# A change to a kernel

A Trainium2 kernel in raw Bass. Each change is traced through the code before it is run; then its result is given, and at the end why.

## The inputs

From the reference program:

~~~python
kernel_name = 'mk_decoder_preln_d1_seqx_r4_104d21'
~~~

The reference program's inputs, by name, type and shape:

~~~text
x: float32 [8, 512, 256]
ctx_1024: float32 [8, 512, 256]
mask_BxSxS2_ik1: int32 [8, 512, 512]
L0_attn_ln_g: float32 [256]
L0_attn_ln_b: float32 [256]
L0_attn_w_qkvb: float32 [256, 1024]
L0_attn_b_qkvb: float32 [1024]
L0_attn_w_out: float32 [256, 256]
L0_attn_b_out: float32 [256]
L0_xattn_gamma: float32 [256]
L0_xattn_beta: float32 [256]
L0_ffn_ln_g: float32 [256]
L0_ffn_ln_b: float32 [256]
L0_ffn_w1: float32 [1024, 256]
L0_ffn_w2: float32 [256, 1024]
~~~

## The kernel

This version passes the check below. Parts that the changes do not touch are left out, as marked.

~~~python
import math
from contextlib import ExitStack
import numpy as np
import concourse.bass as bass
from concourse import mybir
F32 = mybir.dt.float32
BF16 = mybir.dt.bfloat16
I32 = mybir.dt.int32
ALU = mybir.AluOpType
ACT = mybir.ActivationFunctionType
AX = mybir.AxisListType
P = 128
B, S, D = 8, 512, 256
NH, HD = 16, 16
NW = S // P
NT = B * NW
DC = D // P
FF = 1024
FC = FF // P
# ... lines 20 to 24 left out
SEG = 128
# ... lines 26 to 28 left out
ROUND = 12582912.0
BITS = 31
BLOCK = (18, 17)
SAMPLES, SAMPLE, SAMPLE_EVERY = (5, 8), 96, (96, 256)
# ... lines 33 to 35 left out
NB = NT // 4
# ... lines 37 to 40 left out
X_GROUPS = [(0, 2), (2, 8), (8, 14), (14, NCK)]
# ... lines 42 to 49 left out
def by_step(first):
    at = {}
    for q in range(len(GROUPS)):
        for k, n in enumerate(n for n in range(NT) if GROUP_OF[n] == q):
            at.setdefault(first[q] + k // 2, []).append(n)
# ... lines 55 to 70 left out
class Chain:
    def __init__(self, engine, sem):
        self.engine, self.sem, self.k = engine, sem, 0
    def issue(self, instruction):
        self.k += 1
        instruction.then_inc(self.sem, 1)
        return self.k
    def need(self, place):
        self.engine.wait_ge(self.sem, place)
    def __call__(self, instruction):
        self.need(self.issue(instruction))
    def restart(self):
        self.engine.sem_clear(self.sem)
        self.k = 0
def decoder(nc, x, ctx, mask, ln_g, ln_b, w_qkvb, b_qkvb, w_out, b_out, x_gamma, x_beta,
# ... lines 86 to 91 left out
    with ExitStack() as stack:
        def sb(name, shape, dt=F32):
            return stack.enter_context(nc.sbuf_tensor(name, shape, dt))
        def sem(name):
            return stack.enter_context(nc.semaphore(name))
# ... lines 97 to 110 left out
        w1q = sb("w1q", [P, FC, D], BF16)
# ... lines 112 to 136 left out
        wraw = [arena[:, k * 2 * FF:(k + 1) * 2 * FF].rearrange("p (c n) -> p c n", c=(FC, DC)[k]) for k in range(2)]
# ... lines 138 to 169 left out
        gT = take(NT * FF)
        g = gT.rearrange("p (n f) -> p n f", n=NT)
# ... lines 172 to 190 left out
        cand = take_work(NT * FF // SEG * 8)
# ... lines 192 to 194 left out
        gq = [t.bitcast(BF16) for t in (cand, cand2)]
        hq = [take_work(FF // 2).bitcast(BF16) for _ in range(2)]
        hqT = [take_work(FF // 2).bitcast(BF16) for _ in range(2)]
        spare = take_work(NT * FF // SEG * 2)
        kept, ranks, ones_b = spare[:, 0:256], spare[:, 256:320], spare[:, 320:384].bitcast(BF16)
        edge_marks = cand2.bitcast(mybir.dt.uint8)
        marks = [edge_marks[:, 4096 + 256 * e:4352 + 256 * e] for e in range(3)]
        w1t = take_work(DC * FF // 2).bitcast(BF16).rearrange("p (c n) -> p c n", c=DC)
        spare_at = [384]
        def a_few(n, dt=F32):
            spare_at[0] += n
            assert spare_at[0] <= NT * FF // SEG * 2
            return spare[:, spare_at[0] - n:spare_at[0]].bitcast(dt)
        counts, steps, bounds, tops = a_few(EDGES), a_few(EDGES + 1), a_few(3), a_few(8)
        chosen = a_few(3 * EDGES).rearrange("p (a n) -> p a n", a=3)
        edge_i = a_few(EDGES + 1, I32)
        edge = edge_i.bitcast(F32)
        shares = a_few(2, BF16)
        places, low_places, in_order = a_few(8), a_few(8), a_few(8)[0:1, :]
        at_place = a_few(16)[0:1, :].rearrange("p (a n) -> p a n", a=2)
        wanted, outside, guess, guess_f, passed, place, upper, quarter0 = (a_few(1) for _ in range(8))
        lower = [a_few(1) for _ in range(2)]
        quarter = [a_few(3) for _ in range(2)]
        trial = [a_few(3) for _ in range(2)]
        two, two_g = a_few(2), a_few(2)
        base3, fits, row3 = a_few(3), a_few(3), a_few(3)
        guess_i = a_few(1, I32)
        small = sb("small", [P, 28])
        at[0] = 0
        def few(n, dt=F32, rows=P):
            at[0] += n
            return small[0:rows, at[0] - n:at[0]].bitcast(dt)
        v_i = few(1, I32)
        c_i = few(1, I32)
        bits = [few(1, I32) for _ in range(2)]
        next_i = few(1, I32)
        drop_i = few(1, I32)
        keep_i = few(1, I32)
        cnt = few(1)
        acc = few(1)
        acc2 = few(2)
        row2b = few(2, rows=1)
        flag2 = few(2, I32)
        top2 = few(2)
        row2 = few(2, rows=1)
        lowv = few(1)
        amax = few(1)
        sq_s = few(2)
        deq = few(2)
        flag = few(2, I32)
        ps = [stack.enter_context(nc.psum_tensor(f"ps{k}", [P, 512], F32)) for k in range(4)]
        psG = stack.enter_context(nc.psum_tensor("psG", [P, 1024], F32))
        psX = stack.enter_context(nc.psum_tensor("psX", [P, 512], F32))
# ... lines 248 to 254 stand in the diff
             "consts dve pool_own tern_ready tern_T tern_out abs_ready abs_sum "
             "stat_ready biases_ready factors_ready rounded bounded x_sums").split()]
        w_in, vec_in, vec_T, vec_ready, wo_in, wraw_in, const_in = (
            sem(n) for n in "w_in vec_in vec_T vec_ready wo_in wraw_in const_in".split())
        x_in = [sem(f"x_in{k}") for k in range(len(X_GROUPS))]
        xs_in = [sem(f"xs_in{k}") for k in range(4)]
        (u_done, ut_ready, pre1, pre2, prod1, prod2, sexp_dve, kt_ready, rn_ready, k_ready, c_ready, x_done) = [
            sem(n) for n in ("u_done ut_ready pre1 pre2 prod1 prod2 sexp_dve kt_ready rn_ready k_ready c_ready "
                             "x_done").split()]
        (sexp_act, upd_out, ust_ready, kexp_ready, att_out, kraw_ready, oT_ready, dq_ready, beta_ready, nT_ready, qe_ready,
         xn_ready, xr_ready) = [sem(n) for n in (
             "sexp_act upd_out ust_ready kexp_ready att_out kraw_ready oT_ready dq_ready beta_ready nT_ready qe_ready "
             "xn_ready xr_ready").split()]
        (s_mm, uT_mm, g1_mm, g2_mm, ret_mm, rn_T, att_mm, k_mm, q_mm, beta_mm, n_mm, o_mm, w_mm, xn_T) = [
            sem(n) for n in ("s_mm uT_mm g1_mm g2_mm ret_mm rn_T att_mm k_mm q_mm beta_mm n_mm o_mm w_mm "
                             "xn_T").split()]
        att_masked, xb_ready, seeded, half_masked, pool_chain = (sem(n) for n in "att_masked xb_ready seeded half_masked pool_chain".split())
        ctx_in = [sem(f"ctx_in{k}") for k in range(4)]
        (ctx_T, ctxT_ready, q_ready, q_T, qT_ready, logit_mm, logit_ready, prob_ready,
         prob_T, probT_ready, pv_ready, y_ready) = [sem(n) for n in (
             "ctx_T ctxT_ready q_ready q_T qT_ready logit_mm logit_ready prob_ready "
             "prob_T probT_ready pv_ready y_ready").split()]
        (hq_ready, hq_T, hqT_ready, up_mm, act_own, gabs,
# ... lines 278 to 284 stand in the diff
             "h_ready h_last habs_ready cand_taken").split()]
        found = sem("found")
        part = [sem(f"part{k}") for k in range(2)]
        whole = [sem(f"whole{k}") for k in range(2)]
        slow_part = [sem(f"slow_part{k}") for k in range(2)]
        slow_whole = [sem(f"slow_whole{k}") for k in range(2)]
        slow_own = [sem(f"slow_own{k}") for k in range(2)]
        scale_ready = [sem(f"scale_ready{k}") for k in range(2)]
        C = 2
        block = stack.enter_context(nc.Block())
        def query_bank(n):
            return psG[:, 0:D]
        def logit_bank(n):
# ... lines 298 to 303 stand in the diff
        def flat(ap):
            return ap.rearrange("p a n -> p (a n)")
        def turned_norms_bank(m):
            return psS if m < 2 else ps[1]
        def wraw_piece(p):
            return flat(wraw[p // 4])[:, p % 4 * 512:p % 4 * 512 + 512]
        def load_x(engine, k, b):
            first, last = X_GROUPS[k]
            rows = x[b:b + 1, first * CT:last * CT, :].rearrange("a (n t) d -> t (a n) d", t=CT)
            engine.dma_start(xc[b * CT:(b + 1) * CT, first:last, :], rows).then_inc(x_in[k], 16)
        @block.sync
        def _(sp):
            for b in range(B // 2):
                load_x(sp, 0, b)
            for c in range(DC):
                sp.dma_start(wq_s[:, c, :], w_qkvb[c * P:(c + 1) * P, :]).then_inc(w_in, 16)
            for k in (1, 2):
                for b in range(B):
                    load_x(sp, k, b)
            sp.dma_start(wo_s, w_out.rearrange("(c p) n -> p c n", p=P)).then_inc(wo_in, 16)
            sp.dma_start(bb_s, everywhere(b_out)).then_inc(wo_in, 16)
            for b in range(B):
                load_x(sp, 3, b)
            sp.dma_start(wraw[0], w1.rearrange("(c p) n -> p c n", p=P)).then_inc(wraw_in, 16)
            sp.dma_start(wraw[1], w2.rearrange("(c p) n -> p c n", p=P)).then_inc(wraw_in, 16)
            def context(b):
                sp.dma_start(ctx_s[b % 4], ctx_v[:, b:b + 1].rearrange("p a k d -> p (a k) d")).then_inc(ctx_in[b % 4], 16)
                sp.dma_start(mask_s[b % 4], mask_v[:, b:b + 1].rearrange("p a w t -> p (a w) t")).then_inc(ctx_in[b % 4], 16)
            for j in range(NCK):
                w, c = j // 8, j % 8
                if j == 21:
                    sp.wait_ge(tern_ready, 8)
                    for b in range(2):
                        context(b)
                if j == NCK - 2:
                    sp.wait_ge(ret_mm, NCK)
                    for t, vec in ((xg_s, x_gamma), (xb_s, x_beta), (fg_s, f_g), (fb_s, f_b)):
                        sp.dma_start(t[:, :], everywhere(vec)).then_inc(const_in, 16)
                if j == NCK - 1:
                    sp.wait_ge(u_done, NCK)
                    context(2)
                sp.wait_ge(x_done, j + 1)
                for b in range(B):
                    sp.dma_start(xs[c * CT:(c + 1) * CT, w * B + b, :], xc[b * CT:(b + 1) * CT, j, :]).then_inc(xs_in[w], 16)
            sp.wait_ge(o_mm, NCK)
            context(3)
            for b in range(4, B):
# ... lines 351 to 359 left out
        def _(pool):
# ... lines 361 to 430 left out
            def attended_added(n):
                b, w = ORDER[n]
                i = w * B + b
                pool.wait_ge(yn_ready, n + 1)
# ... lines 435 to 457 left out
            def quantised(i):
                t = absb[i % 2][:, :]
                pool.wait_ge(hq_ready, i - 1)
                G.tensor_scalar(t, flat(y[:, 4 * i:4 * i + 4, :]), sq_s[:, 0:1], 127.0, ALU.mult, ALU.min).then_inc(hs_ready, 1)
                pool.wait_ge(hs_ready, i - 1)
                G.tensor_scalar(t, t, -128.0, ROUND, ALU.max, ALU.add).then_inc(hr_ready, 1)
            pool.wait_ge(hr_ready, 2)
            for i in range(2, NB):
                quantised(i)
        @block.scalar
        def _(act):
            A = nc.scalar
            def state(j):
                act.wait_ge(s_mm, j)
                for r in range(2, 4):
                    rows = slice(32 * r, 32 * r + 32)
                    for e in range(2):
                        cols = slice(32 * r + HD * e, 32 * r + HD * e + HD)
                        last = A.activation(sexp[rows, :, cols],
                                            psS[rows, :].rearrange("p (h n) -> p h n", n=32)[:, :, HD * e:HD * e + HD],
                                            ACT.Copy, scale=nparity[rows, e:e + 1])
# ... lines 479 to 484 left out
            def updates_turned(j):
                act.wait_ge(uT_mm, j + 1)
                act.wait_ge(o_mm, j)
                for e in range(2):
                    last = A.activation(ust[:, e, :].rearrange("p (h e d) -> p e h d", e=2, d=HD)[:, e],
                                        ps[0][:, 0:D].rearrange("p (h e d) -> p e h d", e=2, d=HD)[:, e], ACT.Copy)
# ... lines 491 to 499 left out
            def attention_out(j, r):
# ... lines 501 to 503 left out
                A.activation(attn[j % 2][:, r * 512:(r + 1) * 512], ps[(2, 0)[r % 2]][:, :], ACT.Copy).then_inc(att_out, 1)
            def keys(m):
                act.wait_ge(k_mm, m + 1)
                act.wait_ge(n_mm, m)
                for f in range(DC):
                    A.activation(kq[m % 4][:, f * P:(f + 1) * P], ps[1][:, f * P:(f + 1) * P], ACT.Identity,
                                 bias=bcol[:, DC + f:DC + f + 1])
                    last = A.activation(sq[:, f * P:(f + 1) * P], ps[1][:, f * P:(f + 1) * P], ACT.Square,
                                        bias=bcol[:, DC + f:DC + f + 1])
                last.then_inc(kraw_ready, 1)
            def outputs_turned(j):
                act.wait_ge(o_mm, j + 1)
                act.wait_ge(w_mm, j)
                A.activation(oT.rearrange("p (h t) -> p h t", t=CT),
                             psR[j % 2][:, :].rearrange("p (h k t) -> p h k t", k=2, t=CT)[:, :, 1], ACT.Copy, scale=-1.0).then_inc(oT_ready, 1)
            def queries(m):
                act.wait_ge(q_mm, m + 1)
                for f in range(DC):
                    last = A.activation(kq[m % 4][:, CW + f * P:CW + (f + 1) * P], ps[2][:, f * P:(f + 1) * P], ACT.Identity,
                                        bias=bcol[:, f:f + 1])
                last.then_inc(dq_ready, 1)
            def betas(m):
                act.wait_ge(beta_mm, m + 1)
                for f in range(DC):
                    last = A.activation(beta[m % 4][:, f * P:(f + 1) * P], ps[0][:, f * P:(f + 1) * P], ACT.Sigmoid,
                                        bias=bcol[:, 3 * DC + f:3 * DC + f + 1])
                last.then_inc(beta_ready, 1)
            def scaled_by_feature(m):
                act.wait_ge(xn_T, m + 1)
                for c in range(DC):
                    last = A.activation(nT[m % 4][:, c, :], ps[0][:, c * P:(c + 1) * P], ACT.Identity,
                                        bias=lnb_s[:, c:c + 1], scale=lng_s[:, c:c + 1])
                last.then_inc(nT_ready, 1)
            def queries_by_parity(j):
                act.wait_ge(att_mm, 4 * j)
                act.wait_ge(dq_ready, j + 1)
                for e in range(2):
                    last = A.activation(qe[:, :, e, :], kq[j % 4][:, CW:2 * CW].rearrange("p (f t) -> p f t", f=DC),
                                        ACT.Copy, scale=nparity[:, e:e + 1])
                last.then_inc(qe_ready, 1)
            def normed_x(i):
# ... lines 545 to 547 left out
                A.activation(xn[i % 2][:, :], xc[:, i, :], ACT.Identity,
                             bias=mean[:, i:i + 1], scale=scale1[:, i:i + 1]).then_inc(xn_ready, 1)
            def residual(j):
                act.wait_ge(xn_ready, j + 1)
                A.activation(xc[:, j, :], xc[:, j, :], ACT.Identity,
                             bias=shift1[:, j:j + 1], scale=rstd[:, j:j + 1]).then_inc(xr_ready, 1)
            x_moments = Chain(act, x_sums)
            def input_moments(k):
                first = X_GROUPS[3][0] + 2 * k
                if k == 0:
                    act.wait_ge(x_in[3], 16 * B)
                for i in range(first, first + 2):
# ... lines 560 to 563 left out
                x_moments(A.activation(mean[:, first:first + 2], mean[:, first:first + 2], ACT.Copy, scale=-1.0 / D))
                for i in range(first, first + 2):
# ... lines 566 to 575 left out
            def weights_rounded(p):
                act.wait_ge(factors_ready, 1)
                A.activation(wraw_piece(p), wraw_piece(p), ACT.Copy, scale=rgam[:, p // 4:p // 4 + 1],
# ... lines 579 to 595 left out
            def weights_turned(q):
                act.wait_ge(tern_T, q + 1)
                if q < 2:
                    A.activation(w1t[:, q, :], ps[q][:, :].bitcast(BF16), ACT.Copy).then_inc(tern_out, 1)
# ... lines 600 to 607 left out
            def row_means(w):
                act.wait_ge(act_own, (w + 1) * B)
                A.activation(qs[:, w * B:(w + 1) * B], s1[:, w * B:(w + 1) * B], ACT.Copy, scale=-1.0 / D).then_inc(means_known, 1)
# ... lines 611 to 646 left out
            def query(n):
# ... lines 648 to 652 left out
                A.activation(xn[n % 2][:, :], xs[:, i, :], ACT.Identity, bias=qs[:, i:i + 1],
                             scale=qr[:, i:i + 1]).then_inc(q_ready, 1)
            def query_turned(n):
# ... lines 656 to 658 left out
                A.activation(flat(nT[n % 2][:, :, :]), query_bank(n), ACT.Copy, scale=-1.0 / math.sqrt(D)).then_inc(qT_ready, 1)
            def softmax(n):
# ... lines 661 to 663 left out
                A.activation(prob[n % 2], logit[n % 2], ACT.Exp, bias=nmax[n % 4], scale=-1.0,
                             accum_out=psumr[n % 4]).then_inc(prob_ready, 1)
            def probabilities_turned(n):
# ... lines 667 to 669 left out
                A.activation(probT[n % 2], ps[prob_bank(n)][:, :], ACT.Copy).then_inc(probT_ready, 1)
            def attended_normed(n):
# ... lines 672 to 674 left out
                A.activation(y[:, i, :], y[:, i, :], ACT.Identity, bias=shift1[:, i:i + 1],
                             scale=rstd[:, i:i + 1]).then_inc(yn_ready, 1)
            def hidden_normed(n):
# ... lines 678 to 680 left out
                A.activation(y[:, i, :], xs[:, i, :], ACT.Identity, bias=shift1[:, i:i + 1],
                             scale=scale1[:, i:i + 1]).then_inc(hn_ready, 1)
# ... lines 683 to 699 left out
            A.activation(deq[:, 0:1], ones[:, 0:1], ACT.Sigmoid)
# ... lines 701 to 739 left out
                    early_work(j)
                    early_stats(j)
                if exists(j - 1):
                    outputs_turned(j - 1)
                if exists(m):
                    queries(m)
                    betas(m)
                    keys(m)
                if exists(m + 1):
                    scaled_by_feature(m + 1)
                if j == NCK - 1:
                    query(0)
                    query(1)
                    context_whole(0, 0)
                    context_whole(0, 1)
                    query_turned(0)
                    query_turned(1)
                    query(2)
            softmax(1)
            for n in range(STEPS):
                if n < NT:
                    probabilities_turned(n)
                if n + 3 < NT:
                    query(n + 3)
                if n in (4, 5):
                    context_piece(2, 2 * (n - 4))
                for k in NORMED_AT.get(n, ()):
                    attended_normed(k)
                for k in HIDDEN_AT.get(n, ()):
                    hidden_normed(k)
                for k in ABS_AT.get(n, ()):
                    hidden_abs(k)
                if n + 2 < NT:
                    softmax(n + 2)
                if n + 3 < NT:
                    query_turned(n + 3)
                if n in (4, 5):
                    context_piece(2, 2 * (n - 4) + 1)
                elif 6 <= n < NT - 6:
                    context_piece((n + 6) // 4, (n + 6) % 4)
            weights_turned(0)
            weights_turned(1)
            def quantised(i):
                act.wait_ge(hr_ready, i + 1)
                if i >= 2:
                    act.wait_ge(hq_T, i - 1)
                A.activation(hq[i % 2][:, :], absb[i % 2][:, :], ACT.Copy, bias=-ROUND).then_inc(hq_ready, 1)
# ... lines 787 to 798 stand in the diff
            turned(0)
            for i in range(NB):
                for f in range(FC):
                    gelu(i, f)
                    if f == 3 and i + 1 < NB:
                        turned(i + 1)
                if i + 2 < NB:
                    quantised(i + 2)
            weights_turned(2)
            weights_turned(3)
            act.wait_ge(picked, 2 * NT)
            act.wait_ge(found, 1)
            A.activation(two_g, two, ACT.Gelu, scale=deq[:, 0:1]).then_inc(cand_ready, 1)
            def scaled(u):
                A.activation(gT[:, u * FF:(u + 1) * FF], gT[:, u * FF:(u + 1) * FF], ACT.Copy,
                             scale=sq_s[:, 1:2], bias=ROUND).then_inc(gr_ready, 1)
            def quantised_gelu(u):
                act.wait_ge(gr_ready, on_act(u))
                if u >= 8:
                    act.wait_ge(down_mm, 4 * (u // 4 - 1))
                A.activation(gq[u // 4 % 2][:, u % 4 * FF:(u % 4 + 1) * FF], gT[:, u * FF:(u + 1) * FF], ACT.Copy,
                             bias=-ROUND).then_inc(ga_ready, 1)
            act.wait_ge(scale_ready[1], 1)
            for u in range(NT):
                if u not in SCALED_ON_DVE:
                    scaled(u)
                if u - 1 in ROUNDED_ON_ACT:
                    quantised_gelu(u - 1)
        @block.vector
        def _(v):
            V = nc.vector
            own = Chain(v, dve)
            v.sem_inc(out_ready, C)
            T = [t[:, 0:NT] for t in tmp]
            def seed(dst, t):
                own(V.tensor_scalar(dst.bitcast(I32), t.bitcast(I32), -0.5, SEED, ALU.mult, ALU.add))
            def cubic_step(dst, t, m):
                own(V.tensor_tensor(m, dst, dst, ALU.mult))
                own(V.tensor_tensor(m, m, t, ALU.mult))
                own(V.scalar_tensor_tensor(m, m, -10.0 / 3.0, m, ALU.add, ALU.mult))
                own(V.scalar_tensor_tensor(dst, m, 5.0, dst, ALU.add, ALU.mult))
            def newton_step(dst, t, m):
                own(V.tensor_tensor(m, dst, dst, ALU.mult))
                own(V.scalar_tensor_tensor(m, m, -0.5 * 0.375 ** 3, t, ALU.mult, ALU.mult))
                own(V.scalar_tensor_tensor(dst, m, 1.5 * 0.375, dst, ALU.add, ALU.mult))
            def rsqrt(dst, t, m):
                seed(dst, t)
# ... lines 846 to 865 left out
            def root_of(k):
                if k == 0:
                    return psY[:, 0:4].rearrange("p (e n) -> p e n", e=2)
# ... lines 869 to 902 left out
            def ternary_factors():
                v.wait_ge(abs_sum, 1)
                own(V.tensor_reduce(wsum[:, :], ps[1][:, 32:40].rearrange("p (k n) -> p k n", k=2), AX.X, ALU.add))
# ... lines 906 to 985 left out
            def near_products(m):
                v.wait_ge(g2_mm, m)
                for n, first in ((4, 1024), (2, 1536)):
                    key = kq[m % 4][:, 0:CW].rearrange("p (q t) -> p q t", t=2 * n)
                    V.tensor_tensor(PR[:, first:first + 16 * 8 * n].rearrange("p (q t s) -> p q t s", t=n, s=n),
# ... lines 991 to 1002 left out
            def key_norms(m):
# ... lines 1004 to 1006 left out
                squares, half = ps[1][:, 0:NH], ps[1][:, NH:2 * NH]
                own(V.tensor_scalar(squares, squares, -1.0, NORM_EPS * NORM_EPS, ALU.mult, ALU.max))
                own.issue(V.tensor_copy(ss, squares))
                own(V.tensor_scalar(half.bitcast(I32), squares.bitcast(I32), 1, None, ALU.logical_shift_right))
                own(V.tensor_scalar(root.bitcast(I32), half.bitcast(I32), -1.0, SEED, ALU.mult, ALU.add))
# ... lines 1012 to 1026 left out
            def x_added(j):
                v.wait_ge(w_mm, j + 1)
                v.wait_ge(xb_ready, j + 1)
                V.tensor_tensor(xc[:, j, :], xc[:, j, :], ps[2][:, 0:D], ALU.add).then_inc(x_done, 1)
# ... lines 1031 to 1091 left out
            def residual_stats(n):
# ... lines 1093 to 1096 left out
                else:
                    v.wait_ge(yn_ready, n + 1)
# ... lines 1099 to 1108 left out
            def hidden_largest(n):
                v.wait_ge(habs_ready, n + 1)
                for s in range(2):
                    last = V.max(cand[:, (2 * n + s) * 8:(2 * n + s) * 8 + 8], habs[n % 8][:, s * SEG:(s + 1) * SEG])
# ... lines 1113 to 1125 left out
            V.tensor_copy(columns[:, :], ps[2][:, 0:6 * DC]).then_inc(vec_ready, 1)
# ... lines 1127 to 1218 left out
            def largest(k, count, lo, chain, part_s, whole_s, pass_over):
# ... lines 1220 to 1222 left out
                def bit(r, k):
# ... lines 1224 to 1227 left out
                    chain(V.scalar_tensor_tensor(drop_i[:, :], psX[:, 0:1], float(count), bits[k][:, :],
# ... lines 1229 to 1239 left out
                chain(V.tensor_scalar(keep_i[:, :], psX[:, 0:1], float(lo), None, ALU.is_ge))
                pass_over("below")
                chain(V.tensor_copy(top2[:, 0:1], cnt[:, :]))
            def across(part_s, whole_s, n, chain):
                V.tensor_copy(acc2[:, :], top2[:, :]).then_inc(part_s, 1)
                v.wait_ge(whole_s, n)
                chain(V.tensor_reduce(row2[:, :], psX[0:1, 0:2 * P].rearrange("p (a n) -> p a n", a=2), AX.X, ALU.max))
                V.tensor_copy(row2b[:, :], row2[:, :]).then_inc(part_s, 1)
                v.wait_ge(whole_s, n + 1)
            def low_value(chain):
                chain(V.tensor_copy(lowv[:, :], psX[:, 0:1]))
                chain(V.copy_predicated(lowv[:, :], keep_i[:, :], v_i[:, :].bitcast(F32)))
            def narrowed(k, n_cand, hi, lo):
                values, n_kept = cand[:, 0:n_cand], n_cand // KEPT * 8
                c_f = c_i[:, :].bitcast(F32)
                for s in range(SAMPLES[k]):
                    first = s * SAMPLE_EVERY[k]
                    done = own.issue(V.max(ranks[:, 8 * s:8 * s + 8], cand[:, first:first + SAMPLE]))
# ... lines 1258 to 1268 left out
                own(V.tensor_scalar(guess, psX[:, 0:1], 1.0 / (P * SAMPLES[k]), None, ALU.mult))
# ... lines 1270 to 1277 left out
                total = psX[:, 0:EDGES]
# ... lines 1279 to 1295 left out
                for r in range(ROUNDS[k]):
# ... lines 1297 to 1322 left out
                    own(V.tensor_scalar(fits, psX[:, 0:3], wanted, None, ALU.is_ge, ALU.add, accum_out=passed))
# ... lines 1324 to 1331 left out
            def in_last_block(k, kept_k):
# ... lines 1333 to 1339 left out
                own.issue(V.tensor_scalar(place[0:1, :], psX[0:1, 3 * P:3 * P + 1], -1.0, wanted[0:1, :], ALU.mult, ALU.add))
                own.issue(V.max(in_order, psX[0:1, 0:2 * P]))
                own(V.tensor_reduce(row3[0:1, 2:3], psX[0:1, 2 * P:3 * P], AX.X, ALU.max))
# ... lines 1343 to 1346 left out
                own.issue(V.tensor_copy(v_i.bitcast(F32), psX[:, 0:1]))
                own(V.tensor_copy(lowv, psX[:, 1:2]))
            def at_found(k, kept_k, hi, lo):
# ... lines 1350 to 1355 left out
                own.issue(V.tensor_scalar(keep_i, psX[:, 3 * P:3 * P + 1], float(hi - lo), wanted, ALU.add, ALU.is_ge))
                V.tensor_reduce(row3[0:1, 0:2], psX[0:1, 0:2 * P].rearrange("p (a n) -> p a n", a=2), AX.X,
                                ALU.max).then_inc(part[k], 1)
                v.wait_ge(whole[k], 4 + ROUNDS[k])
                own(V.tensor_copy(two[:, 1:2], psX[:, 0:1]))
                V.copy_predicated(two[:, 1:2], keep_i, two[:, 0:1]).then_inc(found, 1)
                v.wait_ge(found, 1)
                own(V.tensor_tensor(flag[:, k:k + 1], psX[:, 1:2], two[:, 1:2], ALU.is_ge))
                v.wait_ge(cand_ready, 1)
                own.issue(V.tensor_copy(v_i.bitcast(F32), two_g[:, 0:1]))
                own(V.tensor_copy(lowv, two_g[:, 1:2]))
            def quantile(k, src, per_part, n_cand, negative_reach):
                lo, hi, wlo, whi = quantile_ranks(per_part * P)
                kept_k = narrowed(k, n_cand, hi, lo)
                if k == 0:
                    in_last_block(k, kept_k)
                    own(V.tensor_tensor(flag[:, k:k + 1], psX[:, 2:3], lowv[:, :], ALU.is_ge))
                else:
                    at_found(k, kept_k, hi, lo)
                V.scalar_tensor_tensor(flag2[:, k:k + 1], lowv[:, :], negative_reach, flag[:, k:k + 1],
                                       ALU.is_le, ALU.max).then_inc(part[k], 1)
                v.wait_ge(part[k], EDGES + 3 * ROUNDS[k] + 5)
                left_out = v.value_load(flag2[0:1, k:k + 1])
                with v.If(left_out > 0):
                    slow = Chain(v, slow_own[k])
                    n_chunk = per_part // FF
                    def in_all(what):
                        slow(V.memset(cnt[:, :], 0.0))
                        with v.Fori(0, n_chunk) as c:
                            slow.restart()
                            chunk = flat(src[:, bass.ds(c, 1), :])
                            slow(V.scalar_tensor_tensor(absb[0][:, :], chunk, -1.0, chunk, ALU.mult, ALU.max))
                            if what == "count":
                                slow(V.tensor_scalar(absb[1][:, :], absb[0][:, :], c_i[:, :].bitcast(F32), None,
                                                     ALU.is_ge, ALU.add, accum_out=acc[:, :]))
                                slow(V.tensor_tensor(cnt[:, :], cnt[:, :], acc[:, :], ALU.add))
                            else:
                                slow(V.scalar_tensor_tensor(absb[1][:, :], absb[0][:, :], c_i[:, :].bitcast(F32),
                                                            absb[0][:, :], ALU.is_lt, ALU.mult))
                                slow(V.tensor_reduce(acc[:, :], absb[1][:, :], AX.X, ALU.max))
                                slow(V.tensor_tensor(cnt[:, :], cnt[:, :], acc[:, :], ALU.max))
                        slow.restart()
                        if what == "count":
                            V.tensor_copy(acc2[:, 0:1], cnt[:, :]).then_inc(slow_part[k], 1)
                    largest(k, hi, lo, slow, slow_part[k], slow_whole[k], in_all)
                    across(slow_part[k], slow_whole[k], BITS + 2, slow)
                    low_value(slow)
                own(V.tensor_scalar(amax[:, :], v_i[:, :].bitcast(F32), whi, None, ALU.mult))
                own(V.scalar_tensor_tensor(amax[:, :], lowv[:, :], wlo, amax[:, :], ALU.mult, ALU.add))
                own(V.tensor_scalar(amax[:, :], amax[:, :], 1e-5, None, ALU.max))
                own(V.reciprocal(acc[:, :], amax[:, :]))
                own(V.tensor_scalar(sq_s[:, k:k + 1], acc[:, :], 127.0, None, ALU.mult))
                own(V.reciprocal(acc[:, :], sq_s[:, k:k + 1]))
                V.tensor_tensor(deq[:, k:k + 1], acc[:, :], gam[:, k:k + 1], ALU.mult).then_inc(scale_ready[k], 1)
                v.wait_ge(scale_ready[k], 1)
            h_chunks = y.rearrange("p (c a) d -> p c (a d)", a=FF // D)
            quantile(0, h_chunks, NT * D, NT * D // SEG * 8, -1.0)
            def quantised(i):
                t = absb[i % 2][:, :]
# ... lines 1415 to 1424 stand in the diff
            for i in range(NB):
                for f in range(FC):
                    largest_of(i * FC + f)
            v.wait_ge(picked, NT * 2)
            own.restart()
            quantile(1, g, NT * FF, NT * FF // SEG * 8, 0.1875)
            def clamped(u):
                t, q = gT[:, u * FF:(u + 1) * FF], gq[u // 4 % 2][:, u % 4 * FF:(u % 4 + 1) * FF]
                if u in ROUNDED_ON_ACT:
                    v.wait_ge(ga_ready, ROUNDED_ON_ACT.index(u) + 1)
                    V.tensor_scalar(q, q, 127.0, -128.0, ALU.min, ALU.max).then_inc(gd_ready, 1)
                    return
                if u in SCALED_ON_DVE:
                    own(V.tensor_scalar(t, t, sq_s[:, 1:2], ROUND, ALU.mult, ALU.add))
                else:
                    v.wait_ge(gr_ready, on_act(u))
                if u >= 8:
                    v.wait_ge(down_mm, 4 * (u // 4 - 1))
                own(V.tensor_scalar(q, t, ROUND + 127.0, -ROUND, ALU.min, ALU.add))
                V.tensor_scalar(q, q, -128.0, None, ALU.max).then_inc(gd_ready, 1)
            def added(n):
                v.wait_ge(down_mm, n + 1)
                xt = xs[:, n, :]
                V.scalar_tensor_tensor(xt, psO[n % 2], deq[:, 1:2], xt, ALU.mult, ALU.add).then_inc(out_ready, 1)
            own.restart()
            for u in (1, 0, 3, 2):
                clamped(u)
            for n in range(NT):
                if n + 4 < NT:
                    clamped(n + 4)
                added(n)
        @block.tensor
        def _(pe):
            M = nc.tensor
            def ternary_sums():
                pe.wait_ge(abs_ready, 8)
                pe.wait_ge(kraw_ready, 15)
                M.matmul(ps[1][:, 32:40], ones[:, :], wabs[:, :], start=True, stop=True).then_inc(abs_sum, 1)
            def weights_turned(q):
                if q == 0:
                    pe.wait_ge(tern_ready, 8)
                for r in range(8):
                    if q < 2:
                        bank, block = ps[q][:, :], w1q[:, r, q * P:(q + 1) * P]
                    else:
                        bank, block = psT[q - 2], w2q[:, r % 2, (4 * (q - 2) + r // 2) * P:(4 * (q - 2) + r // 2 + 1) * P]
                    last = M.transpose(bank.bitcast(BF16)[:, r * P:(r + 1) * P], block, ident_b[:, :])
                last.then_inc(tern_T, 1)
            def state(j):
                pe.wait_ge(ut_ready, j + 1)
                pe.wait_ge(kexp_ready, j + 1)
                for b in range(NH // 2):
                    last = M.matmul(psS[:, b * 64:b * 64 + 64], kexp[:, b, :], utm[:, b * 64:b * 64 + 64],
                                    start=j == 0 and b == 0, stop=True, skip_group_check=True)
                last.then_inc(s_mm, 1)
            def updates_turned(j):
# ... lines 1481 to 1484 left out
                for f in range(DC):
                    last = M.transpose(ps[0][:, f * P:(f + 1) * P], upd[:, f * P:(f + 1) * P], ident[:, :])
                last.then_inc(uT_mm, 1)
            def near_gram(m):
                pe.wait_ge(prod2, m + 1)
                pe.wait_ge(pre1, m + 1)
                M.matmul(psG[:, 0:512], block16[:, :], PR[:, 1024:1536], start=True, stop=True)
                M.matmul(psG[:, 512:896], block16[:, :], PR[:, 1536:1920], start=True, stop=True).then_inc(g2_mm, 1)
            def far_gram(m, f):
                pe.wait_ge(prod1, m + 1)
                pe.wait_ge(pre2, m)
                M.matmul(psG[:, f * 512:(f + 1) * 512], block16[:, :], PR[:, f * 512:(f + 1) * 512],
                         start=True, stop=True).then_inc(g1_mm, 1)
            def retrieval(m):
# ... lines 1499 to 1502 left out
                first = 2 * (m % 4)
                rows = padded[:, first:first + 3, :].rearrange("p z (k h t) -> p h z k t", k=2, t=CT)
                into = psR[m % 2][:, :].rearrange("p (h k t) -> p h k t", k=2, t=CT)
                for h in range(NH):
                    a, b = 1 if h == 0 else 0, 2 if h == NH - 1 else 3
                    last = M.matmul(into[:, h - 1 + a:h - 1 + b], sexp[:, h, :], rows[:, h, a:b],
                                    start=False, stop=True, skip_group_check=True)
                last.then_inc(ret_mm, 1)
            def norms_turned(m):
# ... lines 1512 to 1515 left out
                for f in range(DC):
                    last = M.transpose(turned_norms_bank(m)[:, f * P:(f + 1) * P], rn_wide[:, f * P:(f + 1) * P], ident[:, :])
                last.then_inc(rn_T, 1)
            def attention(j, r):
# ... lines 1520 to 1528 left out
                for f in range(DC):
                    last = M.matmul(ps[(2, 0)[r % 2]][:, f * 2 * P:(f + 1) * 2 * P], kq[j % 4][rows, f * P:(f + 1) * P],
                                    qe[rows, f].rearrange("p e t -> p (e t)"), start=True, stop=True)
                last.then_inc(att_mm, 1)
            def project(out, m, s, sem):
                for f in range(DC):
                    first = s * D + f * P
                    for c in range(DC):
                        last = M.matmul(out[:, f * P:(f + 1) * P], wq_s[:, c, first:first + P], nT[m % 4][:, c, :],
                                        start=c == 0, stop=c == DC - 1)
                last.then_inc(sem, 1)
            def queries(m):
                pe.wait_ge(dq_ready, m)
                pe.wait_ge(nT_ready, m + 1)
                project(ps[2], m, 0, q_mm)
            def betas(m):
                project(ps[0], m, 3, beta_mm)
            def keys(m):
# ... lines 1547 to 1549 left out
                project(ps[1], m, 1, k_mm)
            def values(m):
                into = psR[m % 2][:, :].rearrange("p (f b k t) -> p f k b t", f=DC, k=2, t=CT)
                for f in range(DC):
                    first = 2 * D + f * P
                    for c in range(DC):
                        last = M.matmul(into[:, f, 0], wq_s[:, c, first:first + P], nT[m % 4][:, c, :].rearrange("p (b t) -> p b t", t=CT),
# ... lines 1557 to 1559 left out
            def key_sums(m):
                pe.wait_ge(kraw_ready, m + 1)
                pick = block16[:, :].rearrange("p (h d) -> p h d", d=HD)[:, :, 0]
                for f in range(DC):
                    last = M.matmul(ps[1][:, f * B:(f + 1) * B], sq[:, f * P:(f + 1) * P], pick, start=True, stop=True)
                last.then_inc(n_mm, 1)
            def outputs(j):
# ... lines 1567 to 1569 left out
                for r in range(4):
                    for f in range(DC):
                        for e in range(2):
                            at_ = r * 512 + (2 * f + e) * P
                            cols = slice(f * P + 32 * r, f * P + 32 * r + 32)
                            last = M.matmul(into[32 * r:32 * r + 32, f, 1], ust[:, e, cols],
# ... lines 1576 to 1578 left out
            def mixed(j, m):
# ... lines 1580 to 1585 left out
                for c in range(DC):
                    last = M.matmul(ps[2][:, 0:D], oT[:, c * P:(c + 1) * P], wo_s[:, c, :], start=c == 0, stop=c == DC - 1)
                last.then_inc(w_mm, 1)
            def turn(m):
                pe.wait_ge(xn_ready, m + 1)
                pe.wait_ge(beta_ready, m)
                for c in range(DC):
                    last = M.transpose(ps[0][:, c * P:(c + 1) * P], xn[m % 2][:, c * P:(c + 1) * P], ident[:, :])
                last.then_inc(xn_T, 1)
            def context_whole(b, c):
# ... lines 1596 to 1600 left out
                for u in range(NW):
                    last = M.transpose(context_bank(b, c)[:, u * P:(u + 1) * P], ctx_s[b][:, u, c * P:(c + 1) * P], ident[:, :])
                last.then_inc(ctx_T, 1)
            def context_piece(b, p):
                pe.wait_ge(ctx_in[b % 4], 32 * (b // 4 + 1))
                pe.wait_ge(ctxT_ready, PIECES[b] + p)
                for u in range(2):
                    last = M.transpose(piece_bank[:, u * P:(u + 1) * P],
                                       ctx_s[b % 4][:, p % 2 * 2 + u, p // 2 * P:(p // 2 + 1) * P], ident[:, :])
                last.then_inc(ctx_T, 1)
            def query(n):
# ... lines 1612 to 1614 left out
                for c in range(DC):
                    last = M.transpose(query_bank(n)[:, c * P:(c + 1) * P], xn[n % 2][:, c * P:(c + 1) * P], ident[:, :])
                last.then_inc(q_T, 1)
            def logits(n):
# ... lines 1619 to 1627 left out
                for c in range(DC):
                    last = M.matmul(logit_bank(n), nT[n % 2][:, c, :], ctxT[b % 2][:, c, :], start=c == 0, stop=c == DC - 1)
                last.then_inc(logit_mm, 1)
            def probabilities(n):
# ... lines 1632 to 1636 left out
                for u in range(NW):
                    last = M.transpose(ps[prob_bank(n)][:, u * P:(u + 1) * P], prob[n % 2][:, u * P:(u + 1) * P], ident[:, :])
                last.then_inc(prob_T, 1)
            def attend(n):
# ... lines 1641 to 1644 left out
                for u in range(NW):
                    last = M.matmul(psO[n % 2], probT[n % 2][:, u * P:(u + 1) * P], ctx_s[b % 4][:, u, :],
# ... lines 1647 to 1651 left out
            for _ in range(30):
                M.matmul(psX[:, 0:P], ones[:, :], ones[:, :], start=True, stop=True)
            pe.wait_ge(consts, 4)
            pe.wait_ge(vec_in, 48)
            M.transpose(ps[2][:, 0:6 * DC], vector_rows, ident[0:6 * DC, 0:6 * DC]).then_inc(vec_T, 1)
# ... lines 1657 to 1745 left out
                    pe.wait_ge(qT_ready, n + 3)
                    if n in (4, 5):
                        context_piece(2, 2 * (n - 4) + 1)
                    elif 6 <= n < NT - 6:
                        context_piece((n + 6) // 4, (n + 6) % 4)
                    query(n + 3)
            def combine(part_s, whole_s):
                with pe.Fori(0, BITS + 1) as r:
                    pe.wait_ge(part_s, r + 1)
                    M.matmul(psX[:, 0:1], ones[:, :], acc2[:, 0:1], start=True, stop=True).then_inc(whole_s, 1)
                pe.wait_ge(part_s, BITS + 2)
                for c in range(2):
                    last = M.transpose(psX[0:1, c * P:(c + 1) * P], acc2[:, c:c + 1], ident[:, :])
                last.then_inc(whole_s, 1)
                pe.wait_ge(part_s, BITS + 3)
                M.matmul(psX[:, 0:2], ones[0:1, :], row2b[0:1, :], start=True, stop=True).then_inc(whole_s, 1)
            def quantile(k):
                pe.wait_ge(part[k], 1)
                M.matmul(psX[:, 0:1], ones[:, :], acc2[:, 0:1], start=True, stop=True).then_inc(whole[k], 1)
                pe.wait_ge(part[k], 1 + EDGES)
                M.matmul(psX[:, 0:EDGES], ones[:, :], counts, start=True, stop=True).then_inc(whole[k], 1)
                for r in range(ROUNDS[k]):
                    pe.wait_ge(part[k], 4 + EDGES + 3 * r)
                    M.matmul(psX[:, 0:3], ones_b, shares[:, 0:3], start=True, stop=True).then_inc(whole[k], 1)
                pe.wait_ge(part[k], 3 + EDGES + 3 * ROUNDS[k])
                M.matmul(psX[:, 3 * P:3 * P + 1], ones_b, shares[:, 0:1], start=True, stop=True)
                columns = (tops[:, 0:1], tops[:, 1:2], top2[:, 1:2]) if k == 0 else (tops[:, 0:1], top2[:, 1:2])
                for c, column in enumerate(columns):
                    last = M.transpose(psX[0:1, c * P:(c + 1) * P], column, ident[:, :])
                last.then_inc(whole[k], 1)
                pe.wait_ge(part[k], 4 + EDGES + 3 * ROUNDS[k])
                M.matmul(psX[:, 0:len(columns)], ones[0:1, :], row3[0:1, 0:len(columns)], start=True, stop=True).then_inc(whole[k], 1)
                pe.wait_ge(part[k], EDGES + 3 * ROUNDS[k] + 5)
                left_out = pe.value_load(flag2[0:1, k:k + 1])
                with pe.If(left_out > 0):
                    combine(slow_part[k], slow_whole[k])
            weights_turned(0)
            weights_turned(1)
            quantile(0)
            def turned(i):
                pe.wait_ge(hq_ready, i + 1)
                if i >= 2:
                    pe.wait_ge(hqT_ready, i - 1)
                bank = psT[i % 2].bitcast(BF16)
                for c in range(DC):
                    for r in range(4):
                        last = M.transpose(bank[:, (c * 4 + r) * P:(c * 4 + r + 1) * P],
                                           hq[i % 2][:, r * D + c * P:r * D + (c + 1) * P], ident_b[:, :])
# ... lines 1794 to 1825 stand in the diff
                i, r = n // 4, n % 4
                if r == 0:
                    pe.wait_ge(gd_ready, 4 * (i + 1))
                if n >= 2:
                    pe.wait_ge(out_ready, n - 1 + C)
                for f in range(FC):
                    first = f * 512 + r * P
                    last = M.matmul(psO[n % 2], gq[i % 2][:, first:first + P], w2t[:, f, :], start=f == 0, stop=f == FC - 1)
                last.then_inc(down_mm, 1)
NAMES = ["x", "ctx_1024", "mask_BxSxS2_ik1", "L0_attn_ln_g", "L0_attn_ln_b", "L0_attn_w_qkvb",
         "L0_attn_b_qkvb", "L0_attn_w_out", "L0_attn_b_out", "L0_xattn_gamma", "L0_xattn_beta",
         "L0_ffn_ln_g", "L0_ffn_ln_b", "L0_ffn_w1", "L0_ffn_w2"]
def kernel(**inputs):
    import concourse.bacc as bacc
    from concourse.bass_utils import run_bass_kernel_spmd
    nc = bacc.Bacc("TRN2", target_bir_lowering=False, num_devices=1)
    arrays, args = {}, []
    for name in NAMES:
        a = np.ascontiguousarray(inputs[name])
        arrays[f"in_{name}"] = a
        args.append(nc.dram_tensor(f"in_{name}", a.shape, mybir.dt.from_np(a.dtype), kind="ExternalInput").ap())
    out = nc.dram_tensor("out", (B, S, D), F32, kind="ExternalOutput").ap()
    decoder(nc, *args, out)
    r = run_bass_kernel_spmd(nc, [arrays], core_ids=[0])
    return r.results[0]["out"]
~~~

## The check

Each version is built for the chip and then run in the instruction-level simulator with its race detector on. The run must end, and the outputs must be finite and agree with the reference within bounds. A version can fail by a data race, a semaphore race, a deadlock, NaN or inf, wrong values, a read of memory that it has not written, or a refusal by the build. The simulator fills memory that was never written with NaN and refuses most reads of bytes that still belong to an earlier tile. The race detector takes semaphore waits and drains, with what follows from them, as order. Queue order serves between TensorE's matmuls and transposes, except in the row-tile case below; on another engine it does not order a compute instruction's write after an earlier compute instruction's read, whatever the distance. It also counts as data races, when nothing orders them, two engines on one PSUM bank and 32-partition quadrant, reads included; two matmuls from different row tiles of one tiling mode into one bank and quadrant; and two Pool instructions in which different Q7 cores both read or both write the same 16 partitions, the cores being counted from each operand's start partition. A wait on an engine's compute instruction covers its earlier compute instructions. Most reads of SBUF or PSUM bytes last written under another tensor's name are refused, padding included.

## Change 1, to the kernel above

~~~diff
--- before.py
+++ after.py
@@ -248,7 +248,6 @@
         psY = stack.enter_context(nc.psum_tensor("psY", [P, 512], F32))
         psT = [psG[:, 0:512], psG[:, 512:1024]]
         psO = [psX[:, 0:D], psY[:, 0:D]]
-        tok_ps = [ps[3], psX, psY]
         psS, psR = ps[3], [psX, psY]
         (consts, dve, pool_own, tern_ready, tern_T, tern_out, abs_ready, abs_sum,
          stat_ready, biases_ready, factors_ready, rounded, bounded, x_sums) = [sem(n) for n in (
@@ -278,7 +277,7 @@
          gr_ready, gc_ready, ga_ready, gd_ready, down_mm, out_ready, stored) = [sem(n) for n in (
              "hq_ready hq_T hqT_ready up_mm act_own gabs "
              "gr_ready gc_ready ga_ready gd_ready down_mm out_ready stored").split()]
-        yn_ready, hr_ready, hs_ready, tok_mm, picked, cand_ready = [sem(n) for n in "yn_ready hr_ready hs_ready tok_mm picked cand_ready".split()]
+        yn_ready, hr_ready, hs_ready, picked, cand_ready = [sem(n) for n in "yn_ready hr_ready hs_ready picked cand_ready".split()]
         (means_known, squares_known, q_known, yn_known, hn_known, hn_ready, xbeta_ready, y_scaled, x2_ready, h_scaled,
          h_ready, h_last, habs_ready, cand_taken) = [sem(n) for n in (
              "means_known squares_known q_known yn_known hn_known hn_ready xbeta_ready y_scaled x2_ready h_scaled "
@@ -298,6 +297,8 @@
             return (ps[1][:, :], psG[:, 512:1024], ps[0][:, :])[n % 3]
         def prob_bank(n):
             return 3 - n % 2
+        def up_bank(n):
+            return (ps + [psX, psY])[n % 6][:, :]
         def context_bank(b, c):
             return ((ps[3][:, :], psG[:, 512:1024]), (ps[2][:, :], psX[:, :]))[b][c]
         piece_bank = psG[:, D:2 * D]
@@ -787,12 +788,12 @@
             def turned(i):
                 act.wait_ge(hq_T, i + 1)
                 if i >= 2:
-                    act.wait_ge(tok_mm, FC * (i - 1))
+                    act.wait_ge(up_mm, FC * (i - 1))
                 A.activation(hqT[i % 2][:, :], psT[i % 2].bitcast(BF16), ACT.Copy).then_inc(hqT_ready, 1)
             def gelu(i, f):
                 n = i * FC + f
-                act.wait_ge(up_mm, n + 1)
-                A.activation(gT[:, n * 512:(n + 1) * 512], ps[n % 3][:, :], ACT.Gelu, scale=deq[:, 0:1]).then_inc(gabs, 1)
+                act.wait_ge(picked, n + 1)
+                A.activation(gT[:, n * 512:(n + 1) * 512], up_bank(n), ACT.Gelu, scale=deq[:, 0:1]).then_inc(gabs, 1)
             act.wait_ge(scale_ready[0], 1)
             quantised(0)
             quantised(1)
@@ -1415,10 +1416,10 @@
                 own(V.tensor_scalar(t, flat(y[:, 4 * i:4 * i + 4, :]), sq_s[:, 0:1], 127.0, ALU.mult, ALU.min))
                 V.tensor_scalar(t, t, -128.0, ROUND, ALU.max, ALU.add).then_inc(hr_ready, 1)
             def largest_of(n):
-                v.wait_ge(tok_mm, n + 1)
+                v.wait_ge(up_mm, n + 1)
                 for s in range(4):
                     seg = 4 * n + s
-                    last = V.max(cand[:, seg * 8:seg * 8 + 8], tok_ps[n % 3][:, s * SEG:(s + 1) * SEG])
+                    last = V.max(cand[:, seg * 8:seg * 8 + 8], up_bank(n)[:, s * SEG:(s + 1) * SEG])
                 last.then_inc(picked, 1)
             quantised(0)
             quantised(1)
@@ -1794,32 +1795,23 @@
                 last.then_inc(hq_T, 1)
             def up(i, f):
                 n = i * FC + f
-                if n >= 3:
-                    pe.wait_ge(gabs, n - 2)
+                if n >= 6:
+                    pe.wait_ge(gabs, n - 5)
                 for c in range(DC):
-                    last = M.matmul(ps[n % 3][:, :], w1t[:, c, f * P:(f + 1) * P], hqT[i % 2][:, c * 512:(c + 1) * 512],
+                    last = M.matmul(up_bank(n), w1t[:, c, f * P:(f + 1) * P], hqT[i % 2][:, c * 512:(c + 1) * 512],
                                     start=c == 0, stop=c == DC - 1)
                 last.then_inc(up_mm, 1)
-            def up_by_token(i, f):
-                n, r, half = i * FC + f, f // 2, f % 2
-                if n >= 3:
-                    pe.wait_ge(picked, n - 2)
-                for c in range(DC):
-                    first = c * 512 + r * P
-                    last = M.matmul(tok_ps[n % 3][:, :], hqT[i % 2][:, first:first + P], w1t[:, c, half * 512:half * 512 + 512],
-                                    start=c == 0, stop=c == DC - 1)
-                last.then_inc(tok_mm, 1)
             turned(0)
             pe.wait_ge(tern_out, 2)
             for i in range(NB):
                 pe.wait_ge(hqT_ready, i + 1)
                 for f in range(FC):
                     up(i, f)
-                    up_by_token(i, f)
                     if f == 1 and i + 1 < NB:
                         turned(i + 1)
             weights_turned(2)
             weights_turned(3)
+            pe.wait_ge(gabs, NB * FC)
             quantile(1)
             pe.wait_ge(tern_out, 4)
             for n in range(NT):
~~~

### Trace

1. Hunks in order.
   - `tok_ps = [ps[3], psX, psY]` is removed.
   - Semaphore `tok_mm` is removed.
   - `up_bank(n)` is added: bank n % 6 of ps[0..3], psX, psY.
   - ACT `turned(i)` waits `up_mm` instead of `tok_mm`. `gelu` waits `picked` instead of `up_mm` and reads `up_bank(n)`.
   - Vector `largest_of(n)` waits `up_mm` and reads `up_bank(n)` instead of the token bank.
   - PE `up` writes `up_bank(n)` and waits `gabs >= n - 5` from n = 6. `up_by_token` is gone with its `picked` wait. `pe.wait_ge(gabs, NB * FC)` is added before `quantile(1)`.

2. Names. `tok_ps` and `tok_mm` appear in the printed code only in lines the diff changes; left-out lines cannot be checked. `ps + [psX, psY]` is a list of six [128, 512] F32 tensors, 2 KiB per partition, one bank each. `up_bank` is defined before the engine bodies. Matmul output of 512 fp32 columns fits one bank. `V.max` takes one PSUM input, and ACT may read PSUM, so operands are legal.

3. Two readers per bank. The vector engine and ACT now both read bank n % 6. Could both read it in the same cycle, which the Trainium skill's PSUM page counts as a collision even for two reads? `largest_of(n)` puts `picked` on its fourth max. `gelu` has `act.wait_ge(picked, n + 1)`. For n = 0 ACT waits for picked = 1, so all four maxima of bank 0 have finished. While ACT reads bank n, the vector engine is on n+1 to n+5 at most, because `up(n+6)` needs `gabs >= n + 1`. Different banks, so no conflict.

4. Bank reuse by PE. n = 6 writes ps[0] after `gabs >= 1`, i.e. gelu 0 complete, which itself followed picked 1. Middle: n = 34 (psX, 34 % 6 = 4) waits gabs 29, gelu 28, and 28 % 6 = 4. Last: n = 63 (ps[3]) waits gabs 58, gelu 57, 57 % 6 = 3. The single wait covers both readers, so removing the old `picked` wait leaves no gap.

5. First uses of the six banks. n = 0, 1 write ps[0], ps[1], which held the turned w1; `pe.wait_ge(tern_out, 2)` covers ACT's copies. ps[2], ps[3] held probabilities read by ACT, and psX, psY were read by the vector engine, psX as late as `quantile(0)`. Is n = 4 on psX ordered after that? PE waits `hqT_ready >= 1`; ACT's `turned(0)` follows `act.wait_ge(scale_ready[0], 1)`, which the vector engine raises at the end of `quantile(0)`. A wait on a compute instruction covers its engine's earlier compute instructions, so all those readers are ordered, the slow branch included.

6. hqT reuse. ACT's `turned(i)` overwrites hqT[i % 2], read by the ups of i - 2. For i = 2 the wait is up_mm >= 8, which is all of i = 0; for i = 7 it is 48, all of i = 5. Only `up` reads hqT now, and the tensor-engine page says matmuls complete in program order. The token matmuls' wait is not needed.

7. Deadlock question, since ACT now depends on the vector engine and PE on ACT. i = 0: PE does up 0, 1, then `turned(1)` needing hq_ready 2, given before the loop. Up 2 to 5 follow; up 6 needs gabs 1. Gelu 0 needs picked 1, which needs up_mm 1. After gelu 3, ACT's `turned(1)` needs hq_T 2, already issued. Then gelu 4 to 7 and `quantised(2)`, which needs hr_ready 3 from Pool; Pool's `quantised(2)` needs hr_ready 2 and hq_ready 1. PE at i = 1 does up 8 (gabs 3) and 9, then `turned(2)` needing hq_ready 3. ACT reaches that once up 7 is done, before PE's stall. At i = 2 PE needs hqT_ready 3, issued after gelu 11, whose up precedes. The pattern repeats. At the end gabs 64 = NB * FC needs picked 64, up_mm 64, all issued earlier. No cycle appears.

8. Tail. `weights_turned(2)` and `(3)` write psT[0], psT[1] (psG). ACT's reads of them through `turned(6)` and `turned(7)` are covered by hqT_ready 8. ACT's own copies come after its gelus and wait `tern_T`. `quantile(1)` writes psX, last used at n = 58. The vector read is before `part[1]`, since the vector engine waits `picked` 64. The ACT read of n = 58 would not be covered by `part`; the new wait on gabs 64 covers it. Down matmuls into psX and psY follow that too.

9. gT after the gelus. The slow branch and `clamped` on the vector engine read gT. `at_found` waits `cand_ready`, issued by ACT after every gelu, so these are ordered; ACT's `scaled` waits `scale_ready[1]` downstream of it.

10. Values. Do the candidates still describe the same data? `up` gives features on partitions and 512 tokens on columns, and the removed matmul gave the transpose; over 64 trips both cover 4096 × 1024 products. Both orders sum the same bf16 products, integers times ternary weights, in fp32. Segment index runs 0 to 255, and cand has 32·1024/128·8 = 2048 columns: full and unchanged. Segment membership changes, 128 tokens of one feature instead of 128 features of one token, so more than eight top values may fall in one segment.

11. Does that overflow give wrong values? `flag[:, k:k + 1]` compares the largest dropped-edge value, `psX[:, 1:2]`, against the found one, and `left_out > 0` enters the exact count over all of `g`. That branch reads gT by chunks of FF, independent of layout. A skewed feature would cost time, not correctness. The sampling details in `narrowed` are left out, so whether its guess stays good cannot be traced; the printed fallback guards missed candidates.

12. Weighing. No ordering or value fault was found. The riskiest new access is ACT's gelu reading the bank that the vector engine's maxima read, closed by `act.wait_ge(picked, n + 1)`; next is psX reuse in `quantile(1)`, closed by `pe.wait_ge(gabs, NB * FC)`. The remaining doubt is the changed candidate grouping in unseen selection lines. The forecast is that the version passes.

Verdict before the run: it passes the check (chance of passing: 88 in 100).

### Result

The version passed the check.

## Why change 1 passed

A near version failed with a data race:

~~~text
PsumBankConflict: PSUM bank conflict (core 0): Activation READ(ps0) and the earlier DVE READ(ps0) both use PSUM bank 0, partitions 0-31, and nothing orders them: the earlier instruction is DVE instruction #2227 and engine Activation is only synchronized with DVE instructions through #2223.
Prior Instruction I-9458 : DVE Max out=[dt.float32@work_set+24:[[7900, 128], [1, 8]]] in=[dt.float32@ps0_set+384:[[512, 128], [1, 128]]]  update:S[picked]++1
[cut]
~~~

From that version to this one:

~~~diff
--- before.py
+++ after.py
@@ -793,5 +793,5 @@
             def gelu(i, f):
                 n = i * FC + f
-                act.wait_ge(up_mm, n + 1)
+                act.wait_ge(picked, n + 1)
                 A.activation(gT[:, n * 512:(n + 1) * 512], up_bank(n), ACT.Gelu, scale=deq[:, 0:1]).then_inc(gabs, 1)
             act.wait_ge(scale_ready[0], 1)
@@ -1798,5 +1798,4 @@
                 if n >= 6:
                     pe.wait_ge(gabs, n - 5)
-                    pe.wait_ge(picked, n - 5)
                 for c in range(DC):
                     last = M.matmul(up_bank(n), w1t[:, c, f * P:(f + 1) * P], hqT[i % 2][:, c * 512:(c + 1) * 512],
@@ -1813,4 +1812,5 @@
             weights_turned(2)
             weights_turned(3)
+            pe.wait_ge(gabs, NB * FC)
             quantile(1)
             pe.wait_ge(tern_out, 4)
~~~

The easiest break is one PSUM bank with two readers: `largest_of(n)` and `gelu` both read `up_bank(n)`, and `up_mm` releases the vector engine as soon as the matmul ends. `act.wait_ge(picked, n + 1)` keeps it right. `last.then_inc(picked, 1)` sits on the fourth `V.max`, so ACT starts on a bank only after all four reads of it.

The near version had `act.wait_ge(up_mm, n + 1)` there, so both readers started on the same event. Its message names a DVE Max at `ps0_set+384`, the fourth segment, carrying `S[picked]++1`. ACT was ordered only through #2223, four before #2227. Output offset `work_set+24` equals seg 3 times 8, so the trip is likely n = 0. The near version's `pe.wait_ge(picked, n - 5)` ordered only PE's next write and nothing between the readers.

That line could go because gelu now follows `picked`: `pe.wait_ge(gabs, n - 5)` carries both readers. `pe.wait_ge(gabs, NB * FC)` covers gelu 58's read of psX before `quantile(1)` writes it; the near version lacked that line too, but the message shown is the conflict on ps0, so no run shows what leaving out that line alone would do.

The rule is in the message, and the Trainium skill's PSUM page agrees: two engines on one bank and quadrant collide, reads included.

On a chip. No chip run of this version is shown, and a pass in the simulator leaves that open.

The trace in hindsight. Step 3 decided it: it asked the read-against-read question and closed it with `picked`. The near version's message is exactly the conflict it named. Recounted: trips 34 and 63 wait for gabs 29 and 58; psX is last used at n = 58; `turned(7)` waits for up_mm 48; 256 segments fill 2048 columns. Step 5 on earlier readers of psY, and step 11 on what fills `top2`, lean partly on left-out lines. The pass settles the doubt about candidate grouping for the tested inputs only; whether the slow branch ran is not shown.

To carry over. When a change makes two engines read the same PSUM bank and quadrant, check that the second reader waits on the first reader's last read and not merely on the matmul. Then check that the bank's next writer waits on the last reader in that chain.
